# A change to a kernel

A Trainium2 kernel in raw Bass for eight cores. Each change is traced through the code before it is run; then its result is given, and at the end why.

## The inputs

From the reference program:

~~~python
kernel_name = 'mk_vit_tower_postln_d1_tok_img768_r4_0d0924'
~~~

The reference program's inputs, by name, type and shape, before any split over the cores:

~~~text
x: float32 [64, 3, 96, 96]
L0_tok_w: float32 [192, 3, 16, 16]
L0_tok_b: float32 [192]
L0_attn_ln_w: float32 [192]
L0_attn_ln_b: float32 [192]
L0_attn_mf_in_w: float32 [768, 192]
L0_attn_mf_conv_w: float32 [384, 4]
L0_attn_mf_conv_b: float32 [384]
L0_attn_mf_xproj_w: float32 [44, 384]
L0_attn_mf_dt_w: float32 [384, 12]
L0_attn_mf_dt_b: float32 [384]
L0_attn_mf_A_log: float32 [384, 16]
L0_attn_mf_D: float32 [384]
L0_attn_mf_out_w: float32 [192, 384]
L0_attn_mb_in_w: float32 [768, 192]
L0_attn_mb_conv_w: float32 [384, 4]
L0_attn_mb_conv_b: float32 [384]
L0_attn_mb_xproj_w: float32 [44, 384]
L0_attn_mb_dt_w: float32 [384, 12]
L0_attn_mb_dt_b: float32 [384]
L0_attn_mb_A_log: float32 [384, 16]
L0_attn_mb_D: float32 [384]
L0_attn_mb_out_w: float32 [192, 384]
L0_attn_proj_w: float32 [192, 384]
L0_attn_proj_b: float32 [192]
L0_ffn_phi: float32 [192, 64, 1]
L0_ffn_scale: float32 [1]
L0_ffn_w1: float32 [64, 192, 768]
L0_ffn_b1: float32 [64, 768]
L0_ffn_w2: float32 [64, 768, 192]
L0_ffn_b2: float32 [64, 192]
~~~

## The kernel

This version passes the check below. Parts that the changes do not touch are left out, as marked.

~~~python
import concourse.bass as bass
from concourse import mybir
from contextlib import ExitStack
F32, BF16 = mybir.dt.float32, mybir.dt.bfloat16
ALU = mybir.AluOpType
ACT = mybir.ActivationFunctionType
AX = mybir.AxisListType
CORES = 8
ALL_IMAGES, COLORS, SIDE, PATCH = 64, 3, 96, 16
GRID = SIDE // PATCH
M = GRID * GRID
IMAGES = ALL_IMAGES // CORES
T = IMAGES * M
PIXELS = COLORS * PATCH * PATCH
KC = PIXELS // 128
PIECES = 5
PIECE = (CORES - 1) * T // (PIECES - 1)
REST_RING = 3
HALVES = 2
D = 192
DH = D // 2
DI = 2 * D
# ... lines 23 to 29 stand in the diff
XD = SPLIT + DR
BLK = 2 * M
NBLK = T // BLK
EXPERTS, HID = 64, 768
HC = HID // 128
PAIRS = EXPERTS // 2
FOURS = EXPERTS // 4
W1_COLS = 3 * HID
W2_COLS = 2 * HC * D
PAIR_COLS = W1_COLS + W2_COLS
EARLY, MIDDLE, LATE = 7, 1, 3
SLOTS = EARLY + MIDDLE + LATE
# ... lines 42 to 47 left out
BANK = 512
# ... lines 49 to 51 left out
class Tally:
    def __init__(self, sem):
        self.sem, self.n = sem, 0
    def add(self, instruction):
        instruction.then_inc(self.sem, 1)
        self.n += 1
        return self.n
    def settle(self, engine, instruction):
        engine.wait_ge(self.sem, self.add(instruction))
def allocate(nc, stack, buffers, shapes, dtype=F32):
    for name, shape in shapes.items():
        buffers[name] = stack.enter_context(nc.sbuf_tensor(name, shape, dtype))[:]
def semaphores(nc, stack, names):
    return [stack.enter_context(nc.semaphore(name)) for name in names.split()]
def bank(mem, k, cols=BANK, rows=128, off=0):
    return mem.psum[0:rows, k * BANK + off:k * BANK + off + cols]
def two_banks(mem, k, cols, rows=128):
# ... lines 69 to 75 left out
def row_stats(nc, mem, ve, rows_of, made=None, first=1):
    for i in range(NBLK):
        if made and i % 2 == 0:
            ve.wait_ge(made, first + i // 2)
        last = nc.vector.bn_stats(mem.stats[:, i, :], rows_of(i))
    return last
def layernorm_scale(nc, mem, ve, chain, var_ready):
    for i in range(NBLK):
        last = nc.vector.bn_aggr(mem.moments[:, i, :], mem.stats[:, i, :])
    chain.settle(ve, last)
    nc.vector.tensor_scalar(mem.rstd, mem.moments[:, :, 1], 1e-5, None, ALU.add).then_inc(var_ready, 1)
# ... lines 87 to 96 left out
def hold_clock(nc, mem, k, count):
    for _ in range(count):
        nc.tensor.transpose(bank(mem, k, 128), mem.ident, mem.ident)
def load_w1(engine, mem, w, pair, loaded):
    slot = pair % W1_SLOTS
    engine.dma_start(mem.w1_slots[slot], w["experts"][pair][:, 0:W1_COLS]).then_inc(loaded.w1[slot], 16)
def load_w2(engine, mem, w, pair, loaded):
    slot = pair % SLOTS
    engine.dma_start(mem.w2_slots[slot], w["experts"][pair][:, W1_COLS:]).then_inc(loaded.w2[slot], 16)
# ... lines 106 to 108 left out
def patch_stage(nc, mem, w, loaded):
    with ExitStack() as stack:
# ... lines 111 to 127 left out
        def chunk_cols(p, half=None):
            step = KC // HALVES
            return slice(0, KC * tokens(p)) if half is None else slice(half * step * tokens(p), (half + 1) * step * tokens(p))
        def high(p, half=None):
            return upper_halves(mem.x[p][:, chunk_cols(p, half)])
        def rest(p, half=None):
            return mem.x_rest[p % REST_RING][:, chunk_cols(p, half)]
        def middle(p, half=None):
            return upper_halves(rest(p, half))
        def low(p, half=None):
# ... lines 138 to 143 left out
        with nc.Block() as block:
            @block.sync
            def _(sp):
# ... lines 147 to 156 left out
            def _(pool):
# ... lines 158 to 171 left out
            def _(act):
# ... lines 173 to 193 left out
                for half in range(2):
                    act.wait_ge(cols_made, half + 1)
                    nc.scalar.activation(mem.hT[:, half, :], bank(mem, 2 + half, T, DH), ACT.Identity,
                                         bias=mem.ln_b[:, half:half + 1], scale=mem.ln_w[:, half:half + 1]).then_inc(cols_kept, 1)
                act.wait_ge(cols_kept, 2)
            @block.vector
            def _(ve):
                chain = Tally(chain_sem)
                def split(p):
                    ve.wait_ge(x_loaded[p], 16)
                    if p >= REST_RING:
                        ve.wait_ge(acc_made, p - REST_RING + 1)
                    for half in range(HALVES):
                        raw = mem.x[p][:, chunk_cols(p, half)]
                        nc.vector.tensor_tensor(rest(p, half), raw, high(p, half), ALU.subtract).then_inc(rest_made, 1)
                    for half in range(HALVES):
                        ve.wait_ge(rest_made, HALVES * p + half + 1)
                        nc.vector.tensor_tensor(low(p, half), rest(p, half), middle(p, half), ALU.subtract).then_inc(low_made, 1)
# ... lines 212 to 231 left out
                for half in range(2):
                    raw, peak, scale, inverse = mem.tok_raw[:, half], *(x[:, half:half + 1] for x in (mem.wq_max, mem.wq_scale, mem.wq_inv))
# ... lines 234 to 279 left out
            def _(pe):
# ... lines 281 to 302 left out
                nc.tensor.matmul(bank(mem, 4, NARROW, BLK, WIDE), mem.wq_scale[0:NARROW, 1:2].broadcast_to([NARROW, BLK]),
                                 mem.ident[0:NARROW, 0:NARROW], start=False, stop=True, skip_group_check=True).then_inc(ws_made, 1)
# ... lines 305 to 323 left out
                for p in range(PIECES):
# ... lines 325 to 329 left out
                    for kind, of in enumerate((high, middle, low)):
                        if kind == 1:
                            pe.wait_ge(rest_made, HALVES * (p + 1))
# ... lines 333 to 342 left out
                nc.tensor.transpose(bank(mem, 6, 128, 1), mem.one_max, mem.ident).then_inc(spread, 1)
# ... lines 344 to 355 left out
                for half in range(2):
                    for i in range(NBLK):
                        last = nc.tensor.transpose(bank(mem, 2 + half, BLK, DH, i * BLK), mem.hn[:, i, half * DH:(half + 1) * DH],
                                                   mem.ident[0:BLK, 0:BLK])
# ... lines 360 to 386 stand in the diff
            return tile.rearrange("p (c t) -> p c t", c=CH)
        def images(tile):
# ... lines 389 to 398 stand in the diff
            return mem.psum[:, IN_BANK * BANK:IN_BANK * BANK + W]
        with nc.Block() as block:
            @block.sync
# ... lines 402 to 422 stand in the diff
                            at = (2 * d + part) * 2 * DI + col
                            last = nc.tensor.matmul(out, mem.in_wT[:, at:at + 128], mem.hT[:, part, :], start=part == 0, stop=part == 1)
                    elif kind == "xd":
                        pe.wait_ge(silu_done, (d + 1) * CH)
                        for k in range(CH):
                            at = (d * CH + k) * XD
                            last = nc.tensor.matmul(out[0:XD], mem.xproj_wT[:, at:at + XD], chunk(mem.u[d], k), start=k == 0, stop=k == CH - 1)
                    else:
# ... lines 431 to 437 stand in the diff
                    if u >= 1:
                        pe.wait_ge(in_made, u)
                    nc.tensor.matmul(bank(mem, B_BANK, T), mem.pick[:, n:n + 1].broadcast_to([SPLIT, 128]), mem.split[d],
                                     start=True, stop=True).then_inc(b_made, 1)
                def spread_c(u):
                    d, n = divmod(u, NS)
                    if u >= 1:
                        pe.wait_ge(c_kept, u)
                    nc.tensor.matmul(bank(mem, C_BANK, T), mem.pick[:, NS + n:NS + n + 1].broadcast_to([SPLIT, 128]), mem.split[d],
                                     start=True, stop=True).then_inc(c_made, 1)
                def add_y(u):
                    d, n = divmod(u, NS)
                    if u < UNITS - 1:
                        pe.wait_ge(z_made, u + 1)
# ... lines 452 to 465 stand in the diff
                def out_product(d, c, i):
                    pe.wait_ge(gated, 2 * d + (1 if c == 0 else 2))
                    step = nc.tensor.matmul(out_psum(i), mem.gated[d][:, c * T + i * BLK:c * T + (i + 1) * BLK],
# ... lines 469 to 471 left out
                def first_output(k):
                    if k < NBLK:
                        residual(k)
                    elif k < (1 + CH) * NBLK:
# ... lines 476 to 502 stand in the diff
                for k in range(NS - 3, (1 + CH) * NBLK):
                    first_output(k)
                for i in range(NBLK):
                    out_product(1, 0, i)
                for i in range(NBLK):
                    for c in range(1, CH):
                        step = out_product(1, c, i)
                    if i % 2 == 1:
                        step.then_inc(out_made, 1)
            @block.scalar
            def _(act):
                def start_conv(d, c):
                    act.wait_ge(made, job("u", d, c) + 1)
# ... lines 516 to 562 stand in the diff
                    act.wait_ge(c_made, u + 1)
                    if u >= C_ROWS:
# ... lines 565 to 620 stand in the diff
            def _(ve):
                chain, tap = Tally(ve_chain), Tally(tap_chain)
                def taps(d):
                    tap_at = [0] * CH
                    for c, k in ((0, 1), (0, 2), (1, 1), (0, 3), (1, 2), (2, 1), (1, 3), (2, 2), (2, 3)):
                        if k == 1:
                            ve.wait_ge(conv_started, d * CH + c + 1)
# ... lines 628 to 632 left out
                        step = nc.vector.scalar_tensor_tensor(tile[:, :, now], raw[:, :, then], mem.conv_w[:, at:at + 1],
                                                              tile[:, :, now], ALU.mult, ALU.add)
                        if k < 3:
                            tap_at[c] = tap.add(step)
                        else:
# ... lines 638 to 668 stand in the diff
                        ve.wait_ge((dtu0_ready, dtu1_ready)[d], 1)
                    ve.wait_ge(b_made, u + 1)
                    if u >= 1:
                        ve.wait_ge(scanned, u)
                    row = bank(mem, B_BANK, T).unsqueeze(1).broadcast_to([128, CH, T])
                    nc.vector.tensor_tensor(chunks(in_psum()), chunks(mem.dtu[d]), row, ALU.mult).then_inc(in_made, 1)
                def scan(u):
                    ve.wait_ge(in_made, u + 1)
                    ve.wait_ge(decayed, u + 1)
                    if u >= FLOWS:
                        d, n = divmod(u - FLOWS, NS)
                        if n == NS - 1:
# ... lines 681 to 719 stand in the diff
                ve.wait_ge(scanned, UNITS)
                ve.wait_ge(c_kept, UNITS)
                for c in range(CH):
                    tile = chunk(mem.flow[(UNITS - 1) % FLOWS], c)
                    nc.vector.tensor_tensor(tile, tile, mem.c_row[(UNITS - 1) % C_ROWS], ALU.mult).then_inc(last_z_made, 1)
# ... lines 725 to 734 left out
        last = nc.vector.tensor_copy(mem.xs[:, pairs, 2 * e, e * IMAGES:(e + 1) * IMAGES].rearrange("p n (a i) -> p n a i", i=2), wide[:, e, pairs])
# ... lines 736 to 739 left out
        half = slice(e * 64, (e + 1) * 64)
        last = nc.scalar.activation(mem.xs[half, pairs, 1, e * IMAGES:(e + 1) * IMAGES].rearrange("p n (a i) -> p n a i", i=2),
                                    narrow[half, pairs], ACT.Copy)
    return last
def route_stage(nc, mem, w, loaded):
    with ExitStack() as stack:
        (chain_sem, var_ready, std_ready, normed, xn_ready, xn_turned, xn_kept, l_made, lc_made,
         tok_shift, tok_exp, slot_shift, slot_exp, d_ready, d_turned, d_masked, mask_made, c_ready, xs_made) = semaphores(
# ... lines 748 to 752 left out
        lc_psum = bank(mem, 5, NBLK * EXPERTS, BLK).rearrange("p (a n) -> p a n", a=NBLK)
        d_psum = bank(mem, 6, NBLK * EXPERTS, BLK).rearrange("p (a n) -> p a n", a=NBLK)
        c_psum = bank(mem, C_TURNED_BANK, T, EXPERTS)
# ... lines 756 to 761 stand in the diff
                sp.wait_ge(xs_made, 1)
                load_w2(sp, mem, w, SLOTS - 1, loaded)
            @block.gpsimd
            def _(pool):
# ... lines 766 to 776 left out
            def _(ve):
                chain = Tally(chain_sem)
# ... lines 779 to 782 left out
                for i in range(NBLK):
                    nc.vector.tensor_scalar(mem.xn[:, i, :], sums(mem, i), mem.moments[:, i, 0:1], mem.norm[:, i:i + 1],
                                            ALU.subtract, ALU.mult).then_inc(xn_ready, 1)
# ... lines 786 to 796 left out
                nc.vector.tensor_tensor(eT, lT, over_tokens, ALU.subtract).then_inc(tok_shift, 1)
                ve.wait_ge(lc_made, 1)
                chain.settle(ve, nc.vector.tensor_reduce(mem.slot_stat, lc_psum, AX.X, ALU.max))
                nc.vector.tensor_tensor(lc_psum, lc_psum, over_slots, ALU.subtract).then_inc(slot_shift, 1)
# ... lines 801 to 803 left out
                nc.vector.tensor_tensor(eT, eT, over_tokens, ALU.mult).then_inc(d_ready, 1)
# ... lines 805 to 809 left out
                for i in range(2):
                    nc.vector.tensor_scalar(mem.d_pair[:, :, :, i, :], d_psum.rearrange("p a (n e) -> p a e n", e=2), mem.mask[:, i:i + 1],
                                            None, ALU.mult).then_inc(d_masked, 1)
                nc.vector.tensor_tensor(mem.c_soft, lc_psum, over_slots, ALU.mult).then_inc(c_ready, 1)
# ... lines 814 to 816 left out
            def _(act):
# ... lines 818 to 820 left out
                for half in range(2):
                    act.wait_ge(xn_turned, half + 1)
                    nc.scalar.activation(mem.xnT[:, half, :], turn_psum[half], ACT.Copy).then_inc(xn_kept, 1)
# ... lines 824 to 831 left out
            def _(pe):
# ... lines 833 to 870 left out
def expert_stage(nc, mem, w, out, loaded):
    with ExitStack() as stack:
# ... lines 873 to 877 left out
        with nc.Block() as block:
            @block.sync
            def _(sp):
# ... lines 881 to 902 left out
            def _(pe):
# ... lines 904 to 967 left out
                def bias():
# ... lines 969 to 988 left out
            def _(act):
# ... lines 990 to 994 left out
                def keep_ys(g):
# ... lines 996 to 998 left out
                    nc.scalar.activation(mem.ys, bank(mem, DOWN_BANK, D), ACT.Copy).then_inc(ys_kept, 1)
                lay_narrow(nc, mem, slice(2, PAIRS)).then_inc(narrow_laid, 1)
                nc.scalar.activation(mem.cT, bank(mem, C_TURNED_BANK, T, EXPERTS), ACT.Copy).then_inc(c_kept, 1)
# ... lines 1002 to 1009 left out
            def _(ve):
                chain = Tally(chain_sem)
                lay_wide(nc, mem, slice(2, PAIRS)).then_inc(wide_laid, 1)
                for g in range(FOURS):
# ... lines 1014 to 1020 left out
                    for hh in range(2):
                        for a in range(2):
# ... lines 1023 to 1025 left out
                            nc.vector.tensor_tensor(dst.rearrange("p t (e b) -> p t e b", e=2), src.rearrange("p t (e b) -> p t e b", e=2),
                                                    b1.unsqueeze(3).broadcast_to([128, 3, 2, IMAGES]), ALU.add).then_inc(biased, 1)
# ... lines 1028 to 1030 left out
                    nc.vector.tensor_tensor(mem.share.rearrange("p (b t) -> p b t", t=M), bank(mem, SHARE_BANK, T).rearrange("p (b t) -> p b t", t=M),
                                            mem.owner.unsqueeze(2).broadcast_to([128, IMAGES, M]), ALU.mult).then_inc(share_kept, 1)
# ... lines 1033 to 1035 left out
def build(nc, w, out):
    buffers = {}
    with ExitStack() as stack:
        buffers["psum"] = stack.enter_context(nc.psum_tensor("psum", [128, 8 * BANK], F32))[:]
# ... lines 1040 to 1047 left out
        size = KC * PIECE
        buffers["x_rest"] = [early[:, k * size:(k + 1) * size] for k in range(REST_RING)]
        lows = early[:, REST_RING * size:REST_RING * size + X_COLS // 2].bitcast(BF16)
        buffers["x_low"] = [lows[:, 0:KC * T]] + [lows[:, KC * (T + p * PIECE):KC * (T + (p + 1) * PIECE)] for p in range(PIECES - 1)]
        assert REST_RING * size + X_COLS // 2 <= EARLY * PAIR_COLS - X_COLS
        slots = [early[:, s * PAIR_COLS:(s + 1) * PAIR_COLS] for s in range(EARLY)]
# ... lines 1054 to 1060 stand in the diff
        assert 3 * W >= W1_COLS
        allocate(nc, mixer, buffers, {
# ... lines 1063 to 1069 stand in the diff
                "tok_raw": [128, 2, PIXELS], "packout": [DH, sum(PACKOUT.values())], "ones": [128, 128], "tok_ab": [128, 2],
                "wq_max": [128, 2], "wq_scale": [128, 2], "wq_inv": [128, 2], "f_max": [128, 2, PIECES - 1], "f_min": [128, 2, PIECES - 1],
                "ends": [128, 2, 2], "one_max": [128, 1], "own_peak": [BLK, 1], "top_max": [1, 1], "q_scale": [BLK, 1], "q_inv": [BLK, 1],
                "ws_row": [BLK, D], "b_row": [BLK, D], "h": [BLK, NBLK, D], "hn": [BLK, NBLK, D], "proj_bias": [BLK, D],
                "phi_sq": [DH, 2 * EXPERTS], "phi_n2": [DH, EXPERTS], "phi_scale": [DH, 1]})
# ... lines 1075 to 1090 stand in the diff
        buffers["xnT"] = last[0:DH, cut:cut + 2 * T].rearrange("p (h t) -> p h t", h=2)
        buffers["eT"] = last[0:EXPERTS, cut + 2 * T:cut + 3 * T]
        assert cut + 3 * T <= W2_COLS
        rows = buffers["rows"][0:BLK]
# ... lines 1095 to 1102 stand in the diff
            "ys": [128, D], "share": [128, T]})
        at = 0
        for name, cols in (("up_out", HID // 2), ("biased", HC * 32), ("hidden", HC * 32)):
# ... lines 1106 to 1108 left out
        mem = type("Memory", (), buffers)
        loaded = type("Loaded", (), {part: semaphores(nc, stack, " ".join(f"loaded_{part}_{s}" for s in range(W1_SLOTS)))
# ... lines 1111 to 1165 left out
~~~

## The check

Each version is built for the chip and then run in the instruction-level simulator with its race detector on. The run must end, and the outputs must be finite and agree with the reference within bounds. A version can fail by a data race, a semaphore race, a deadlock, NaN or inf, wrong values, a read of memory that it has not written, or a refusal by the build. The simulator fills memory that was never written with NaN and refuses most reads of bytes that still belong to an earlier tile.

## Change 1, to the kernel above

~~~diff
--- before.py
+++ after.py
@@ -23,7 +23,7 @@
 CH = DI // 128
 W = CH * T
 HALF = W // 2
-C_ROWS, FLOWS = 3, 3
+C_ROWS, DECAYS, FLOWS = 3, 3, 4
 NS, DR = 16, 12
 BC = 2 * NS
 SPLIT = 3 * BC
@@ -360,27 +360,30 @@
                     last.then_inc(cols_made, 1)
                 hold_clock(nc, mem, 7, 4)
 Y_BANK, B_BANK, C_BANK, IN_BANK = (0, 6), 2, 3, 4
-SKIP_UNITS = (8, 10, 12, 14)
-PRELUDE = ([("u", d, c) for d in range(2) for c in range(CH)] + [("z", 0, 0), ("z", 0, 1), ("xd", 0, 0), ("z", 0, 2)]
-           + [("dt", 0, c) for c in range(CH)] + [("z", 1, 0), ("xd", 1, 0), ("z", 1, 1), ("z", 1, 2)]
-           + [("dt", 1, c) for c in range(CH)])
-READERS = {("u", 0): "v", ("u", 1): "v", ("z", 0): "a", ("z", 1): "a", ("xd", 0): "v", ("xd", 1): "v", ("dt", 0): "av", ("dt", 1): "v"}
+PRELUDE = ([("u", d, c) for d in range(2) for c in range(CH)] + [("z", 0, 0), ("xd", 0, 0)] + [("dt", 0, c) for c in range(CH)])
+READERS = {"u": "v", "z": "a", "xd": "v", "dt": "av"}
+LAZY = ([("z", 0, 1), ("z", 0, 2), ("xd", 1, 0)] + [("dt", 1, c) for c in range(CH)] + [("z", 1, c) for c in range(CH)])
+LAZY_BANK = 6
+PE_LAZY = {3: (2,), 5: (3, 4), 6: (5,), 12: (6, 7), 13: (8,)}
+SKIP_UNITS = {8: (0, 0), 10: (0, 1), NS + 4: (1, 0), NS + 6: (1, 1)}
 def mixer_stage(nc, mem, w, loaded):
     with ExitStack() as stack:
-        (made, act_freed, ve_freed, conv_started, conv_done, tap_chain, silu_done, xd_kept, high_kept, split_ready, exp_done, err_done, less_error,
-         logged, sized, dt0_ready, dt1_ready, dtu0_ready, dtu1_ready, skip_ready, b_made, c_made, c_kept, decayed, in_made,
-         scanned, z_made, last_z_made, y_added, y_whole, zeroed, gated, out_made, ve_chain, rest_made) = semaphores(
+        (made, act_freed, ve_freed, lazy_made, lazy_freed, conv_started, conv_done, tap_chain, silu_done, xd_kept, high_kept, split_ready,
+         split_chain, exp_done, one_made, err_done, less_error, logged, sized, dt0_ready, dt1_ready, dtu0_ready, dtu1_ready, skip_ready,
+         b_made, c_made, c_kept, decayed, in_made, scanned, z_made, last_z_made, y_added, y_whole, zeroed, gate1_ready, gated, out_made,
+         ve_chain, rest_made) = semaphores(
             nc, stack, " ".join("m_" + x for x in (
-                "made act_freed ve_freed conv_started conv_done tap_chain silu xd_kept high_kept split_ready exp err less_error "
-                "logged sized dt0_ready dt1_ready dtu0_ready dtu1_ready skip b_made c_made c_kept decayed in_made "
-                "scanned z_made last_z y_added y_whole zeroed gated out_made ve_chain rest").split()))
+                "made act_freed ve_freed lazy_made lazy_freed conv_started conv_done tap_chain silu xd_kept high_kept split_ready "
+                "split_chain exp one_made err less_error logged sized dt0_ready dt1_ready dtu0_ready dtu1_ready skip "
+                "b_made c_made c_kept decayed in_made scanned z_made last_z y_added y_whole zeroed gate1 gated out_made "
+                "ve_chain rest").split()))
         UNITS = 2 * NS
         def job(*what):
             return PRELUDE.index(what)
         def job_bank(*what):
             return (job(*what) + 6) % 8
         def freed(j, engine):
-            return sum(engine in READERS[kind, d] for kind, d, _ in PRELUDE[:j + 1])
+            return sum(engine in READERS[kind] for kind, _, _ in PRELUDE[:j + 1])
         def chunk(tile, c):
             return tile[:, c * T:(c + 1) * T]
         def chunks(tile):
@@ -389,10 +392,13 @@
             return tile.rearrange("p (b t) -> p b t", t=M)
         def half(tile, a):
             return tile[:, a * HALF:(a + 1) * HALF]
-        def t_exp(d):
-            return mem.flow[2 * d]
-        def t_one(d):
-            return (mem.flow[1], mem.dtu[1])[d]
+        def lazy(*what):
+            return LAZY.index(what)
+        def lazy_bank(*what):
+            return bank(mem, LAZY_BANK + lazy(*what) % 2, T)
+        t_exp = (mem.flow[0], mem.gate[1])
+        t_one = (mem.flow[1], mem.dtu[1])
+        t_log = (mem.flow[2], mem.dtu[1])
         def out_psum(i):
             return bank(mem, i // 2, D, BLK, (i % 2) * D)
         def in_psum():
@@ -402,21 +408,15 @@
             def _(sp):
                 for pair in range(EARLY):
                     load_pair(sp, mem, w, pair, loaded)
-                sp.wait_ge(made, len(PRELUDE))
+                load_w1(sp, mem, w, SLOTS, loaded)
+                sp.wait_ge(lazy_made, len(LAZY))
                 for pair in range(EARLY, EARLY + MIDDLE):
                     load_pair(sp, mem, w, pair, loaded)
-                load_w1(sp, mem, w, SLOTS, loaded)
-                load_w2(sp, mem, w, EARLY + MIDDLE, loaded)
                 sp.wait_ge(gated, 2)
                 load_w1(sp, mem, w, EARLY + MIDDLE, loaded)
             @block.tensor
             def _(pe):
-                def project(j):
-                    kind, d, c = PRELUDE[j]
-                    if j >= 8:
-                        pe.wait_ge(act_freed, freed(j - 8, "a"))
-                        pe.wait_ge(ve_freed, freed(j - 8, "v"))
-                    out = bank(mem, job_bank(kind, d, c), T)
+                def product(out, kind, d, c):
                     if kind in "uz":
                         col = (c + (CH if kind == "z" else 0)) * 128
                         for part in range(2):
@@ -431,7 +431,16 @@
                         pe.wait_ge(xd_kept, d + 1)
                         last = nc.tensor.matmul(out, mem.dt_wT[SPLIT:XD, d * DI + c * 128:d * DI + (c + 1) * 128], mem.xd[d][SPLIT:XD],
                                                 start=True, stop=True)
-                    last.then_inc(made, 1)
+                    return last
+                def project(j):
+                    if j >= 8:
+                        pe.wait_ge(act_freed, freed(j - 8, "a"))
+                        pe.wait_ge(ve_freed, freed(j - 8, "v"))
+                    product(bank(mem, job_bank(*PRELUDE[j]), T), *PRELUDE[j]).then_inc(made, 1)
+                def project_lazy(k):
+                    if k >= 2:
+                        pe.wait_ge(lazy_freed, k - 1)
+                    product(lazy_bank(*LAZY[k]), *LAZY[k]).then_inc(lazy_made, 1)
                 def spread_b(u):
                     d, n = divmod(u, NS)
                     pe.wait_ge(split_ready, d + 1)
@@ -452,14 +461,14 @@
                     for a in range(2):
                         if u == UNITS - 1:
                             pe.wait_ge(last_z_made, CH - 1 + a)
-                        last = nc.tensor.matmul(bank(mem, Y_BANK[d] + a, HALF), mem.ident, half(mem.flow[u % FLOWS], a), start=u == 0, stop=n == NS - 1)
+                        last = nc.tensor.matmul(bank(mem, Y_BANK[d] + a, HALF), mem.ident, half(mem.flow[u % FLOWS], a), start=n == 0, stop=n == NS - 1)
                         if n == NS - 1:
                             last.then_inc(y_whole, 1)
                     if n < NS - 1:
                         last.then_inc(y_added, 1)
                 def add_skip(d, a):
                     pe.wait_ge(skip_ready, d * CH + CH - 1 + a)
-                    nc.tensor.matmul(bank(mem, Y_BANK[d] + a, HALF), mem.ident, half(mem.gated[d], a), start=d == 1, stop=False)
+                    nc.tensor.matmul(bank(mem, Y_BANK[d] + a, HALF), mem.ident, half(mem.gated[d], a), start=False, stop=False)
                 def residual(i):
                     pe.wait_ge(gated, 1)
                     nc.tensor.matmul(out_psum(i), mem.ident[0:BLK, 0:BLK], mem.h2[:, i, :], start=i % 2 == 0, stop=False, skip_group_check=True)
@@ -476,27 +485,27 @@
                         out_product(0, *divmod(k - NBLK, NBLK))
                 for j in range(len(PRELUDE)):
                     project(j)
-                pe.wait_ge(act_freed, freed(job("z", 1, CH - 1), "a"))
-                hold_clock(nc, mem, job_bank("z", 1, CH - 1), 40)
-                pe.wait_ge(act_freed, freed(job("z", 1, 1), "a"))
-                pe.wait_ge(ve_freed, freed(job("z", 1, 1), "v"))
+                for c in range(2):
+                    pe.wait_ge(act_freed, freed(job("dt", 0, c), "a"))
+                    pe.wait_ge(ve_freed, freed(job("dt", 0, c), "v"))
+                    project_lazy(c)
                 spread_b(0)
                 spread_c(0)
-                hold_clock(nc, mem, job_bank("z", 1, CH - 1), 30)
                 for u in range(UNITS):
                     if u + 1 < UNITS:
                         spread_b(u + 1)
+                        spread_c(u + 1)
+                    for k in PE_LAZY.get(u, ()):
+                        project_lazy(k)
                     if u == 1:
                         pe.wait_ge(act_freed, freed(len(PRELUDE) - 1, "a"))
                         pe.wait_ge(ve_freed, freed(len(PRELUDE) - 1, "v"))
-                    if u + 1 < UNITS:
-                        spread_c(u + 1)
+                    if u == NS + 1:
+                        pe.wait_ge(lazy_freed, len(LAZY))
                     if u > 0:
                         add_y(u - 1)
                     if u in SKIP_UNITS:
-                        add_skip(*divmod(SKIP_UNITS.index(u), 2))
-                    if u == 5:
-                        hold_clock(nc, mem, Y_BANK[1], 4)
+                        add_skip(*SKIP_UNITS[u])
                     if NS + 1 < u < UNITS - 1:
                         first_output(u - NS - 2)
                 add_y(UNITS - 1)
@@ -516,47 +525,70 @@
                     nc.scalar.activation(chunk(mem.u[d], c), bank(mem, job_bank("u", d, c), T), ACT.Identity,
                                          bias=mem.conv_b[:, d * CH + c:d * CH + c + 1],
                                          scale=mem.conv_w[:, (d * CH + c) * 4 + 3:(d * CH + c) * 4 + 4]).then_inc(conv_started, 1)
-                def silu_channels(d):
-                    for c in range(CH):
-                        act.wait_ge(conv_done, d * CH + c + 1)
-                        nc.scalar.activation(chunk(mem.u[d], c), chunk(mem.u[d], c), ACT.Silu).then_inc(silu_done, 1)
+                def silu_channel(d, c):
+                    act.wait_ge(conv_done, d * CH + c + 1)
+                    nc.scalar.activation(chunk(mem.u[d], c), chunk(mem.u[d], c), ACT.Silu).then_inc(silu_done, 1)
                 def silu_gate(d, c):
-                    act.wait_ge(made, job("z", d, c) + 1)
-                    nc.scalar.activation(chunk(mem.gate[d], c), bank(mem, job_bank("z", d, c), T), ACT.Silu).then_inc(act_freed, 1)
+                    if (d, c) == (0, 0):
+                        act.wait_ge(made, job("z", 0, 0) + 1)
+                        nc.scalar.activation(chunk(mem.gate[0], 0), bank(mem, job_bank("z", 0, 0), T), ACT.Silu).then_inc(act_freed, 1)
+                    else:
+                        act.wait_ge(lazy_made, lazy("z", d, c) + 1)
+                        nc.scalar.activation(chunk(mem.gate[d], c), lazy_bank("z", d, c), ACT.Silu).then_inc(lazy_freed, 1)
+                def keep_z(c):
+                    act.wait_ge(lazy_made, lazy("z", 1, c) + 1)
+                    act.wait_ge(less_error, 1)
+                    nc.scalar.activation(chunk(mem.gate[1], c), lazy_bank("z", 1, c), ACT.Copy).then_inc(lazy_freed, 1)
+                def silu_kept():
+                    act.wait_ge(lazy_freed, len(LAZY))
+                    nc.scalar.activation(mem.gate[1], mem.gate[1], ACT.Silu).then_inc(gate1_ready, 1)
                 def keep_xd(d):
-                    act.wait_ge(made, job("xd", d, 0) + 1)
-                    xd_psum = bank(mem, job_bank("xd", d, 0), T, XD)
+                    if d == 0:
+                        act.wait_ge(made, job("xd", 0, 0) + 1)
+                        xd_psum = bank(mem, job_bank("xd", 0, 0), T, XD)
+                    else:
+                        act.wait_ge(lazy_made, lazy("xd", 1, 0) + 1)
+                        xd_psum = lazy_bank("xd", 1, 0)[0:XD]
                     nc.scalar.activation(mem.xd[d][SPLIT:XD], xd_psum[SPLIT:XD], ACT.Copy).then_inc(xd_kept, 1)
                     nc.scalar.activation(mem.split[d], xd_psum[0:SPLIT], ACT.Copy).then_inc(high_kept, 1)
+                    if d == 1:
+                        nc.scalar.activation(mem.xd[1][0:SPLIT], xd_psum[0:SPLIT], ACT.Copy).then_inc(lazy_freed, 1)
                 def skip(d, c):
                     act.wait_ge((dtu0_ready, dtu1_ready)[d], 1)
                     nc.scalar.activation(chunk(mem.gated[d], c), chunk(mem.u[d], c), ACT.Copy,
                                          scale=mem.d_skip[:, d * CH + c:d * CH + c + 1]).then_inc(skip_ready, 1)
-                def sizes():
-                    for c in range(CH):
-                        act.wait_ge(made, job("dt", 0, c) + 1)
-                        nc.scalar.activation(chunk(t_exp(0), c), bank(mem, job_bank("dt", 0, c), T), ACT.Abs,
-                                             bias=mem.dt_b[:, c:c + 1]).then_inc(act_freed, 1)
+                def size(c):
+                    act.wait_ge(made, job("dt", 0, c) + 1)
+                    nc.scalar.activation(chunk(t_exp[0], c), bank(mem, job_bank("dt", 0, c), T), ACT.Abs,
+                                         bias=mem.dt_b[:, c:c + 1]).then_inc(act_freed, 1)
+                def size_and_rest(c):
+                    act.wait_ge(lazy_made, lazy("dt", 1, c) + 1)
+                    dt_psum, bias = lazy_bank("dt", 1, c), mem.dt_b[:, CH + c:CH + c + 1]
+                    nc.scalar.activation(chunk(t_exp[1], c), dt_psum, ACT.Abs, bias=bias).then_inc(sized, 1)
+                    nc.scalar.activation(chunk(mem.dt[1], c), dt_psum, ACT.Relu, bias=bias).then_inc(lazy_freed, 1)
                 def exp_sizes(d):
                     if d == 0:
                         act.wait_ge(act_freed, freed(job("dt", 0, CH - 1), "a"))
                     else:
                         act.wait_ge(sized, CH)
-                    nc.scalar.activation(t_exp(d), t_exp(d), ACT.Exp, scale=(-1.0, 1.0)[d]).then_inc(exp_done, 1)
+                    nc.scalar.activation(t_exp[d], t_exp[d], ACT.Exp, scale=-1.0).then_inc(exp_done, 1)
                 def log_sizes(d):
-                    act.wait_ge(err_done, d + 1)
-                    nc.scalar.activation(t_one(d), t_one(d), ACT.Ln).then_inc(logged, 1)
+                    if d == 0:
+                        act.wait_ge(one_made, 1)
+                    else:
+                        act.wait_ge(err_done, 1)
+                    nc.scalar.activation(t_log[d], t_one[d], ACT.Ln).then_inc(logged, 1)
                 def decay(u):
                     d, n = divmod(u, NS)
                     act.wait_ge((dt0_ready, dt1_ready)[d], 1)
-                    if n < 2:
-                        act.wait_ge(zeroed, 2 * d + n + 1)
+                    if n < DECAYS:
+                        act.wait_ge(zeroed, DECAYS * d + n + 1)
                     live = slice(1, M) if d == 0 else slice(0, M - 1)
-                    if u >= 2:
-                        act.wait_ge(scanned, u - 1)
+                    if u >= DECAYS:
+                        act.wait_ge(scanned, u - DECAYS + 1)
                     for c in range(CH):
                         at = (d * CH + c) * NS + n
-                        last = nc.scalar.activation(images(chunk(mem.decay[u % 2], c))[:, :, live], images(chunk(mem.dt[d], c))[:, :, live],
+                        last = nc.scalar.activation(images(chunk(mem.decay[u % DECAYS], c))[:, :, live], images(chunk(mem.dt[d], c))[:, :, live],
                                                     ACT.Exp, scale=mem.a_neg[:, at:at + 1])
                     last.then_inc(decayed, 1)
                 def keep_c(u):
@@ -565,56 +597,102 @@
                         act.wait_ge(z_made, u - C_ROWS + 1)
                     nc.scalar.activation(mem.c_row[u % C_ROWS], bank(mem, C_BANK, T), ACT.Copy).then_inc(c_kept, 1)
                 act.preload_act_table(ACT.Silu)
-                for d in range(2):
-                    for c in range(CH):
-                        start_conv(d, c)
-                silu_channels(0)
+                for c in range(CH):
+                    start_conv(0, c)
+                start_conv(1, 0)
+                silu_channel(0, 0)
+                start_conv(1, 1)
+                silu_channel(0, 1)
+                silu_channel(0, 2)
+                start_conv(1, 2)
                 silu_gate(0, 0)
-                silu_gate(0, 1)
                 keep_xd(0)
-                silu_gate(0, 2)
-                silu_channels(1)
-                sizes()
-                silu_gate(1, 0)
-                keep_xd(1)
-                silu_gate(1, 1)
-                silu_gate(1, 2)
                 act.preload_act_table(ACT.Exp)
+                for c in range(CH):
+                    size(c)
                 exp_sizes(0)
-                exp_sizes(1)
-                nc.scalar.activation(mem.dt[1], mem.dt[1], ACT.Relu).then_inc(rest_made, 1)
-                for d in range(2):
-                    log_sizes(d)
+                act.preload_act_table(ACT.Ln)
+                log_sizes(0)
+                act.preload_act_table(ACT.Exp)
                 decay(0)
+                decay(1)
                 for u in range(UNITS):
-                    if u < UNITS - 1:
-                        decay(u + 1)
                     keep_c(u)
-                    if 6 <= u < 6 + 2 * CH:
-                        skip(*divmod(u - 6, CH))
+                    if u + 2 < UNITS:
+                        decay(u + 2)
+                    if u == 1:
+                        for c in range(CH):
+                            silu_channel(1, c)
+                        silu_gate(0, 1)
+                        silu_gate(0, 2)
+                        act.preload_act_table(ACT.Exp)
+                    if 2 <= u < 2 + CH:
+                        skip(0, u - 2)
+                    if u == 4:
+                        keep_xd(1)
+                    if u == 6:
+                        size_and_rest(0)
+                        size_and_rest(1)
+                    if u == 7:
+                        size_and_rest(2)
+                        exp_sizes(1)
+                    if u == 10:
+                        act.preload_act_table(ACT.Ln)
+                        log_sizes(1)
+                        act.preload_act_table(ACT.Exp)
+                    if u == 13:
+                        keep_z(0)
+                        keep_z(1)
+                    if u == 14:
+                        keep_z(2)
+                    if NS <= u < NS + CH:
+                        skip(1, u - NS)
+                    if u == NS + 5:
+                        silu_kept()
+                        act.preload_act_table(ACT.Exp)
                 act.preload_act_table(ACT.Sqrt)
             @block.gpsimd
             def _(pool):
+                chain = Tally(split_chain)
+                mid, low = slice(BC, 2 * BC), slice(2 * BC, SPLIT)
                 def z(u):
                     pool.wait_ge(scanned, u + 1)
+                    if NS - DECAYS <= u < NS:
+                        nc.gpsimd.memset(images(mem.decay[u % DECAYS])[:, :, M - 1:M], 0.0).then_inc(zeroed, 1)
                     pool.wait_ge(c_kept, u + 1)
                     nc.gpsimd.tensor_tensor(chunks(mem.flow[u % FLOWS]), chunks(mem.flow[u % FLOWS]),
                                             mem.c_row[u % C_ROWS].unsqueeze(1).broadcast_to([128, CH, T]), ALU.mult).then_inc(z_made, 1)
-                for k in range(2):
+                def lower_parts(d):
+                    nc.gpsimd.tensor_copy(mem.split[d][mid], mem.xd[d][mid])
+                    chain.settle(pool, nc.gpsimd.tensor_copy(mem.split[d][low], mem.xd[d][low]))
+                    nc.gpsimd.tensor_tensor(mem.split[d][low], mem.xd[d][low], mem.split[d][low], ALU.subtract).then_inc(split_ready, 1)
+                for k in range(DECAYS):
                     nc.gpsimd.memset(images(mem.decay[k])[:, :, 0:1], 0.0).then_inc(zeroed, 1)
-                for d in range(2):
-                    pool.wait_ge(err_done, d + 1)
-                    if d == 0:
-                        pool.wait_ge(ve_freed, freed(job("dt", 0, CH - 1), "v"))
-                    else:
-                        pool.wait_ge(rest_made, 1)
-                    nc.gpsimd.tensor_tensor(mem.dt[d], mem.dt[d], t_exp(d), ALU.subtract).then_inc(less_error, 1)
-                pool.wait_ge(logged, 2)
-                pool.wait_ge(less_error, 2)
-                nc.gpsimd.tensor_tensor(mem.dt[1], mem.dt[1], t_one(1), ALU.add).then_inc(dt1_ready, 1)
+                pool.wait_ge(ve_freed, freed(job("xd", 0, 0), "v"))
+                lower_parts(0)
                 for u in range(UNITS - 1):
                     z(u)
-                    if u == 4:
+                    if u == 5:
+                        pool.wait_ge(high_kept, 2)
+                        pool.wait_ge(lazy_freed, lazy("xd", 1, 0) + 1)
+                        chain.settle(pool, nc.gpsimd.tensor_tensor(mem.xd[1][0:SPLIT], mem.xd[1][0:SPLIT], mem.split[1], ALU.subtract))
+                    if u == 6:
+                        lower_parts(1)
+                    if u == 7:
+                        pool.wait_ge(exp_done, 2)
+                        nc.gpsimd.tensor_scalar(t_one[1], t_exp[1], 1.0, None, ALU.add).then_inc(one_made, 1)
+                    if u == 8:
+                        pool.wait_ge(one_made, 2)
+                        nc.gpsimd.scalar_tensor_tensor(t_exp[1], t_one[1], 1.0, t_exp[1], ALU.subtract, ALU.subtract).then_inc(err_done, 1)
+                    if u == 9:
+                        pool.wait_ge(err_done, 1)
+                        pool.wait_ge(lazy_freed, lazy("dt", 1, CH - 1) + 1)
+                        nc.gpsimd.tensor_tensor(mem.dt[1], mem.dt[1], t_exp[1], ALU.subtract).then_inc(less_error, 1)
+                    if u == 11:
+                        pool.wait_ge(logged, 2)
+                        pool.wait_ge(less_error, 1)
+                        nc.gpsimd.tensor_tensor(mem.dt[1], mem.dt[1], t_log[1], ALU.add).then_inc(dt1_ready, 1)
+                    if u == 12:
                         pool.wait_ge(dt1_ready, 1)
                         nc.gpsimd.tensor_tensor(mem.dtu[1], mem.dt[1], mem.u[1], ALU.mult).then_inc(dtu1_ready, 1)
             @block.vector
@@ -638,31 +716,26 @@
                             step.then_inc(conv_done, 1)
                             ve.wait_ge(conv_done, d * CH + c + 1)
                             ve.sem_inc(ve_freed, 1)
-                def split_rest(d):
-                    mid, low = slice(BC, 2 * BC), slice(2 * BC, SPLIT)
-                    ve.wait_ge(high_kept, d + 1)
-                    nc.vector.tensor_tensor(mem.xd[d][0:SPLIT], bank(mem, job_bank("xd", d, 0), T, SPLIT), mem.split[d],
+                def split_rest():
+                    ve.wait_ge(high_kept, 1)
+                    nc.vector.tensor_tensor(mem.xd[0][0:SPLIT], bank(mem, job_bank("xd", 0, 0), T, SPLIT), mem.split[0],
                                             ALU.subtract).then_inc(ve_freed, 1)
-                    ve.wait_ge(ve_freed, freed(job("xd", d, 0), "v"))
-                    nc.vector.tensor_copy(mem.split[d][mid], mem.xd[d][mid])
-                    chain.settle(ve, nc.vector.tensor_copy(mem.split[d][low], mem.xd[d][low]))
-                    nc.vector.tensor_tensor(mem.split[d][low], mem.xd[d][low], mem.split[d][low], ALU.subtract).then_inc(split_ready, 1)
-                def biased_size(c):
-                    ve.wait_ge(made, job("dt", 1, c) + 1)
-                    nc.vector.tensor_scalar(chunk(mem.dt[1], c), bank(mem, job_bank("dt", 1, c), T), mem.dt_b[:, CH + c:CH + c + 1], None,
-                                            ALU.add).then_inc(ve_freed, 1)
-                def less_size(c):
-                    ve.wait_ge(ve_freed, freed(job("dt", 1, c), "v"))
-                    nc.vector.scalar_tensor_tensor(chunk(t_exp(1), c), chunk(mem.dt[1], c), -1.0, chunk(mem.dt[1], c),
-                                                   ALU.mult, ALU.min).then_inc(sized, 1)
                 def rest_of_size(c):
-                    ve.wait_ge(act_freed, freed(job("dt", 0, c), "a"))
+                    ve.wait_ge(made, job("dt", 0, c) + 1)
                     nc.vector.tensor_scalar(chunk(mem.dt[0], c), bank(mem, job_bank("dt", 0, c), T), mem.dt_b[:, c:c + 1], 0.0,
                                             ALU.add, ALU.max).then_inc(ve_freed, 1)
-                def one_plus_exp(d):
-                    ve.wait_ge(exp_done, d + 1)
-                    chain.settle(ve, nc.vector.tensor_scalar(t_one(d), t_exp(d), 1.0, None, ALU.add))
-                    nc.vector.scalar_tensor_tensor(t_exp(d), t_one(d), 1.0, t_exp(d), ALU.subtract, ALU.subtract).then_inc(err_done, 1)
+                def steps():
+                    ve.wait_ge(exp_done, 1)
+                    nc.vector.tensor_scalar(t_one[0], t_exp[0], 1.0, None, ALU.add).then_inc(one_made, 1)
+                    ve.wait_ge(one_made, 1)
+                    chain.settle(ve, nc.vector.scalar_tensor_tensor(t_exp[0], t_one[0], 1.0, t_exp[0], ALU.subtract, ALU.subtract))
+                    ve.wait_ge(ve_freed, freed(job("dt", 0, CH - 1), "v"))
+                    chain.settle(ve, nc.vector.tensor_tensor(mem.dt[0], mem.dt[0], t_exp[0], ALU.subtract))
+                    ve.wait_ge(logged, 1)
+                    nc.vector.tensor_tensor(mem.dt[0], mem.dt[0], t_log[0], ALU.add).then_inc(dt0_ready, 1)
+                    ve.wait_ge(split_ready, 1)
+                    ve.wait_ge(dt0_ready, 1)
+                    nc.vector.tensor_tensor(mem.dtu[0], mem.dt[0], mem.u[0], ALU.mult).then_inc(dtu0_ready, 1)
                 def state_in(u):
                     d, n = divmod(u, NS)
                     if n == 0:
@@ -681,39 +754,25 @@
                             ve.wait_ge(y_whole, 2)
                         else:
                             ve.wait_ge(y_added, u - FLOWS + 1 - d)
-                    if u == 2:
-                        ve.wait_ge(dt1_ready, 1)
                     order = slice(None, None, 1) if u < NS else slice(W - 1, None, -1)
                     tile = mem.flow[u % FLOWS]
-                    nc.vector.tensor_tensor_scan(tile[:, order], mem.decay[u % 2][:, order], in_psum()[:, order], 0.0,
+                    nc.vector.tensor_tensor_scan(tile[:, order], mem.decay[u % DECAYS][:, order], in_psum()[:, order], 0.0,
                                                  ALU.mult, ALU.add).then_inc(scanned, 1)
                 def gate(d, a):
                     ve.wait_ge(y_whole, 2 * d + a + 1)
+                    if d == 0:
+                        ve.wait_ge(lazy_freed, lazy("z", 0, CH - 1) + 1)
+                    else:
+                        ve.wait_ge(gate1_ready, 1)
                     nc.vector.tensor_tensor(half(mem.gated[d], a), bank(mem, Y_BANK[d] + a, HALF), half(mem.gate[d], a), ALU.mult).then_inc(gated, 1)
                 taps(0)
                 taps(1)
-                split_rest(0)
+                split_rest()
                 for c in range(CH):
                     rest_of_size(c)
-                split_rest(1)
-                biased_size(0)
-                biased_size(1)
-                less_size(0)
-                biased_size(2)
-                less_size(1)
-                less_size(2)
-                one_plus_exp(0)
-                one_plus_exp(1)
-                ve.wait_ge(logged, 1)
-                ve.wait_ge(less_error, 1)
-                nc.vector.tensor_tensor(mem.dt[0], mem.dt[0], t_one(0), ALU.add).then_inc(dt0_ready, 1)
-                ve.wait_ge(dt0_ready, 1)
-                nc.vector.tensor_tensor(mem.dtu[0], mem.dt[0], mem.u[0], ALU.mult).then_inc(dtu0_ready, 1)
+                steps()
                 for u in range(UNITS):
                     state_in(u)
-                    if u in (NS - 1, NS):
-                        ve.wait_ge(scanned, u)
-                        nc.vector.memset(images(mem.decay[(u - 1) % 2])[:, :, M - 1:M], 0.0).then_inc(zeroed, 1)
                     scan(u)
                     if u in (NS + 2, NS + 3):
                         gate(0, u - NS - 2)
@@ -756,6 +815,7 @@
         with nc.Block() as block:
             @block.sync
             def _(sp):
+                load_w2(sp, mem, w, EARLY + MIDDLE, loaded)
                 for pair in range(EARLY + MIDDLE + 1, SLOTS - 1):
                     load_pair(sp, mem, w, pair, loaded)
                 load_w1(sp, mem, w, SLOTS - 1, loaded)
@@ -1054,7 +1114,7 @@
         with ExitStack() as prelude:
             allocate(nc, prelude, buffers, {"pack96": [DH, sum(PACK96.values())], "dt_wT": [XD, 2 * DI], "hT": [DH, 2, T]})
             buffers |= parts(buffers["pack96"], PACK96)
-        allocate(nc, stack, buffers, {"middle_slot": [128, MIDDLE * PAIR_COLS], "w1_slot": [128, W1_COLS], "w2_slot": [128, W2_COLS]})
+        allocate(nc, stack, buffers, {"middle_slot": [128, MIDDLE * PAIR_COLS], "w1_slot": [128, W1_COLS]})
         slots += [buffers["middle_slot"]]
         mixer = stack.enter_context(ExitStack())
         allocate(nc, mixer, buffers, {"dt0": [128, W], "dtu0": [128, W], "gate0": [128, W]})
@@ -1063,7 +1123,6 @@
             "pack128": [128, sum(PACK128.values())], "a_neg": [128, 2 * CH * NS], "mix_wT": [128, 2, CH, D], "dtu1": [128, W]})
         allocate(nc, mixer, buffers, {"pick": [SPLIT, BC]}, BF16)
         buffers |= parts(buffers["pack128"], PACK128)
-        buffers["xd"] = [buffers["dtu0"][0:XD, d * T:(d + 1) * T] for d in range(2)]
         buffers["xproj_wT"] = buffers["dtu1"][:, 0:2 * CH * XD]
         with ExitStack() as before:
             allocate(nc, before, buffers, {
@@ -1075,16 +1134,16 @@
             allocate(nc, before, buffers, {"tok_wT": [128, KC, D]}, BF16)
             buffers |= parts(buffers["packout"], PACKOUT)
         with ExitStack() as during:
-            names = ("u0", "u1", "decay0", "decay1", *(f"flow{i}" for i in range(FLOWS)), "dt1", "gate1")
-            allocate(nc, during, buffers, {**{x: [128, W] for x in names}, **{f"c_row{i}": [128, T] for i in range(C_ROWS)}})
+            names = ("u0", "u1", "decay0", "decay1", "flow0", "flow1", "flow2", "flow3", "dt1", "gate1", "decay2")
+            allocate(nc, during, buffers, {**{x: [128, W] for x in names}, **{f"c_row{i}": [128, T] for i in range(C_ROWS)}, "xd1": [XD, T]})
+            buffers["xd"] = [buffers["dtu0"][0:XD, 0:T], buffers["xd1"]]
             allocate(nc, during, buffers, {"split0": [SPLIT, T], "split1": [SPLIT, T]}, BF16)
-        for x, n in (("u", 2), ("decay", 2), ("flow", FLOWS), ("dt", 2), ("dtu", 2), ("gate", 2), ("c_row", C_ROWS), ("split", 2)):
+        for x, n in (("u", 2), ("decay", DECAYS), ("flow", FLOWS), ("dt", 2), ("dtu", 2), ("gate", 2), ("c_row", C_ROWS), ("split", 2)):
             buffers[x] = [buffers[f"{x}{i}"] for i in range(n)]
         buffers["gated"] = buffers["u"]
         mixer.close()
-        late = stack.enter_context(nc.sbuf_tensor("late_slots", [128, W1_COLS + (LATE - 1) * PAIR_COLS], F32))[:]
-        late_w1, late = late[:, 0:W1_COLS], late[:, W1_COLS:]
-        slots += [None] + [late[:, s * PAIR_COLS:(s + 1) * PAIR_COLS] for s in range(LATE - 1)]
+        late = stack.enter_context(nc.sbuf_tensor("late_slots", [128, LATE * PAIR_COLS], F32))[:]
+        slots += [late[:, s * PAIR_COLS:(s + 1) * PAIR_COLS] for s in range(LATE)]
         last = slots[SLOTS - 1][:, W1_COLS:]
         cut = NBLK * D
         buffers["xn"] = last[0:BLK, 0:cut].rearrange("p (i d) -> p i d", i=NBLK)
@@ -1095,8 +1154,8 @@
         cut = NBLK * EXPERTS
         buffers["c_soft"] = rows[:, 0:cut].rearrange("p (i n) -> p i n", i=NBLK)
         buffers["d_pair"] = rows[:, cut:cut + NBLK * 4 * PAIRS].rearrange("p (i e b n) -> p i e b n", i=NBLK, e=2, b=2)
-        buffers["w1_slots"] = [late_w1 if slot is None else slot[:, 0:W1_COLS] for slot in slots] + [buffers["w1_slot"]]
-        buffers["w2_slots"] = [buffers["w2_slot"] if slot is None else slot[:, W1_COLS:] for slot in slots]
+        buffers["w1_slots"] = [slot[:, 0:W1_COLS] for slot in slots] + [buffers["w1_slot"]]
+        buffers["w2_slots"] = [slot[:, W1_COLS:] for slot in slots]
         allocate(nc, stack, buffers, {
             "xs": [128, PAIRS, 3, 2 * IMAGES], "cT": [EXPERTS, T], "mask": [BLK, 2], "owner4": [128, 4, IMAGES], "owner2": [128, 2, IMAGES],
             "owner": [128, IMAGES], "norm": [BLK, NBLK], "tok_stat": [EXPERTS, IMAGES], "slot_stat": [BLK, NBLK],
~~~

### Trace

1. Hunks in order.
   - Constants: `DECAYS = 3`, `FLOWS = 4`.
   - `PRELUDE` shrinks to 11 jobs, and `LAZY` has 9 jobs on banks 6 and 7. `SKIP_UNITS` and the semaphore list change.
   - `t_exp` is re-aliased, and `t_log` is added.
   - Sync: `load_w1(SLOTS)` moves to the front, and the wait becomes `lazy_made` 9.
   - PE: `project_lazy`, Y start flags, clock holds removed.
   - ACT: new interleaving, `size_and_rest`, `keep_z`, `silu_kept`.
   - Pool: `lower_parts`, decay memsets, direction-1 softplus.
   - DVE: `split_rest`, `rest_of_size`, `steps`, `gate`.
   - Route: w2 load. Allocation: `w2_slot` removed, `decay2`, `flow3` and `xd1` added.

2. Semaphore names: the tuple holds 40 names and the joined strings hold 40, in matching order. Closed.

3. Space. `w2_slot` frees 2304*4 = 9216 B. `flow3` and `decay2` add 2*864*4 = 6912 B and `xd1` adds 288*4 = 1152 B. Net is -1152 B. `late_slots` grows by 9216 B after the mixer closes, which the removed slot pays for. Closed.

4. Prelude banks are (j+6)%8: u in 6,7,0,1,2,3; z00 in 4; xd0 in 5; dt0 in 6,7,0. `freed` gives act: z00=1, dt0=2,3,4; and ve: u=1..6, xd=7, dt0=8,9,10. Job 8 waits ve 1, job 9 ve 2, job 10 ve 3: the u banks are drained first.

5. Lazy jobs. 0 and 1 go to banks 6 and 7 after act 2/ve 8 and act 3/ve 9. Job k waits `lazy_freed >= k-1`.
   - PE u=3, job 2 needs 1: ACT at u=1 gives `silu_gate(0, 1)`. It also needs `silu_done` 6, from the same ACT trip.
   - u=5, jobs 3 and 4 need 2 and 3: `keep_xd(1)` at ACT u=4, whose `lazy_made` 3 came at PE u=3.
   - u=6, job 5 needs 4: `size_and_rest(0)` at ACT u=6, with `lazy_made` 4 from PE u=5.
   - u=13, job 8 needs 7: `keep_z(0)` at ACT u=13, while `spread_c(14)` precedes it with `c_kept` 14.
   No cycle. At u=17 `pe.wait_ge(lazy_freed, len(LAZY))` precedes `add_y(16)` on banks 6 and 7.

6. Decay edges. Pool memsets column M-1 at u=13,14,15, on decay[1], [2], [0], with `zeroed` 4,5,6. `decay(16)`, (17), (18) use indices 1,2,0 and wait 4,5,6. The memset follows `scanned` 14, 15, 16. `decay(16)` at ACT u=14 needs z(13) only up to its memset, which precedes the `c_kept` wait. It needs `dt1_ready`, given at Pool u=11. No cycle.

7. Flow reuse. `scan(4)` waits `y_added` 1. `scan(19)` waits `y_whole` 2. `scan(20)` has d=1 and waits 20-4+1-1=16, namely 15 increments plus `add_y(16)`. `c_row` waits `z_made` u-2. Correct.

8. Direction-1 softplus. Pool writes `t_one[1]` = dtu1 after `exp_done` 2. dtu1 also holds `xproj_wT`, last read by lazy job 2, which precedes the dt1 jobs on PE, whose matmuls complete in order. `gate[1]` as `t_exp[1]` is last read before `less_error` 1, and `keep_z` waits for that. `one_made` is incremented by DVE, then by Pool, whose increment needs `exp_done` 2, issued by ACT after `log_sizes(0)`; DVE's own wait for 1 precedes `dt0_ready`, which gates `decay(0)` on ACT. Ordered.

9. Direction-0 aliases. Ln reads flow1 and writes flow2; `scan(1)` follows `logged` 1. xd0 lies in dtu0, and `ve.wait_ge(split_ready, 1)` precedes the dtu0 write. PE's read of xd0 is covered by `made` 11. Closed.

10. Can the early `load_w1(sp, mem, w, SLOTS, loaded)` hit hT? `middle_slot` covers 4608 columns from the prelude base. in_wT, dt_wT and hT take 3072+768+576=4416 if in_wT is in `PACK96`. The rest of `PACK96` is left out, so this stays undecided. The middle slot itself waits for `lazy_made` 9, after the last read of hT.

11. Y start flags: `start=n == 0` begins banks 0/1 at `add_y(0)` and banks 6/7 at `add_y(16)`; skips come at units 8,10 and 20,22 with `start=False`. `gate(0, a)` waits `lazy_freed` 2 and `gate(1, a)` waits `gate1_ready`. Good.

12. Who reads the dt0 banks? ACT: `act.wait_ge(made, job("dt", 0, c) + 1)`, then an Abs read of `job_bank("dt", 0, c)`. DVE formerly began `rest_of_size` with `ve.wait_ge(act_freed, freed(job("dt", 0, c), "a"))`, so it read after ACT. Now it has `ve.wait_ge(made, job("dt", 0, c) + 1)`. For c=0 both wait for made 9 and read bank 6, partitions 0 to 127; for c=1 made 10 and bank 7; for c=2 made 11 and bank 0.
   Does an earlier edge order them? Before c=0, ACT has `keep_xd(0)` and a table load; DVE has `split_rest` after `high_kept` 1. Neither waits for the other's dt0 read. `exp_done`, the next ACT-to-DVE edge, is waited for only in `steps()`, after all three reads. Nothing orders them.
   The Trainium skill's PSUM page says ScalarE and VectorE reading one bank and quadrant together collide, reads against reads included, with mostly wrong data. The suspicion stands.

13. Can timing keep them apart? ACT's table load may let DVE start first, but three ACT reads and three DVE reads over 288 columns each follow closely, and PE releases later jobs to both with one `made` increment. Luck of timing is not an order. Other shared banks retain theirs: taps wait for `conv_started`, `split_rest` for `high_kept`, and both lazy dt1 readers are on ACT.

14. Remaining: Pool `scalar_tensor_tensor` works on SBUF only; the Trainium skill does not say whether Pool refuses it. `lower_parts` settles the low copy before reading it back, and its slices start at partitions 32 and 64. No fault shown.

15. Forecast: the lost ACT-before-DVE order in `rest_of_size` on banks 6, 7 and 0 is the one fault found, and it comes before the first scan. The expected report is a PSUM bank conflict. Doubt remains because both accesses are reads of the same finished data; a detector that ignores read pairs would let the version pass, since the handshakes traced close.

Verdict before the run: it fails with a data race (chance of passing: 42 in 100).

### Result

The version was refused by the build.

~~~text
ValueError: I-1484: Engine Pool is invalid for TensorScalarPtr instruction. Must be DVE. A scalar_tensor_tensor runs only on the Vector engine (DVE), and the compiler refuses the program. Use nc.vector.scalar_tensor_tensor
  line 1221, in kernel: build(nc, w, out)
  line 1172, in build: mixer_stage(nc, mem, w, loaded)
  line 654, in mixer_stage: @block.gpsimd
  line 686, in _: nc.gpsimd.scalar_tensor_tensor(t_exp[1], t_one[1], 1.0, t_exp[1], ALU.subtract, ALU.subtract).then_inc(err_done, 1)
~~~

## Trying a fix

The build refuses `nc.gpsimd.scalar_tensor_tensor` at line 686: the error on I-1484 allows that instruction only on DVE. The change set this off by moving direction 1's error term to Pool at `u == 8`. The term is (t_one - 1) - t_exp, and `t_one[1]` must survive for `log_sizes(1)`, so splitting it into Pool instructions needs another buffer. A DVE instruction needs none, but must follow `one_made` 2 and precede `err_done` 1, for which Pool waits at `u == 9` and ACT at `u == 10`. It is the only printed Pool call of this kind. Separately, step 12's fault is real on the chip: ACT and DVE may read banks 6, 7 and 0 together, so `rest_of_size` needs its former `act_freed` waits for 2, 3 and 4.

~~~diff
--- before.py
+++ after.py
@@ -682,7 +682,4 @@
                         pool.wait_ge(exp_done, 2)
                         nc.gpsimd.tensor_scalar(t_one[1], t_exp[1], 1.0, None, ALU.add).then_inc(one_made, 1)
-                    if u == 8:
-                        pool.wait_ge(one_made, 2)
-                        nc.gpsimd.scalar_tensor_tensor(t_exp[1], t_one[1], 1.0, t_exp[1], ALU.subtract, ALU.subtract).then_inc(err_done, 1)
                     if u == 9:
                         pool.wait_ge(err_done, 1)
@@ -722,5 +719,5 @@
                                             ALU.subtract).then_inc(ve_freed, 1)
                 def rest_of_size(c):
-                    ve.wait_ge(made, job("dt", 0, c) + 1)
+                    ve.wait_ge(act_freed, freed(job("dt", 0, c), "a"))
                     nc.vector.tensor_scalar(chunk(mem.dt[0], c), bank(mem, job_bank("dt", 0, c), T), mem.dt_b[:, c:c + 1], 0.0,
                                             ALU.add, ALU.max).then_inc(ve_freed, 1)
@@ -775,4 +772,7 @@
                     state_in(u)
                     scan(u)
+                    if u == 9:
+                        ve.wait_ge(one_made, 2)
+                        nc.vector.scalar_tensor_tensor(t_exp[1], t_one[1], 1.0, t_exp[1], ALU.subtract, ALU.subtract).then_inc(err_done, 1)
                     if u in (NS + 2, NS + 3):
                         gate(0, u - NS - 2)
~~~

DVE accepts the instruction. After `scan(9)` its wait needs Pool's `z(7)` and ACT's exponential at `u == 7`, neither of which needs a later scan. Pool then finds `err_done` 1 at `u == 9`, so no cycle appears and the increment count stays one. The restored waits depend only on ACT's `size(c)`, which needs nothing from DVE after `taps(0)`. No memory is added. The remaining risk is a fault hidden by the refusal, above all in left-out lines such as `PACK96` and its extent beside `w1_slot`. Chance of passing: 77 in 100.

The patched version failed with a data race.

~~~text
RaceCondition: Serialization hazard (Pool instruction with Q7 core 2 writing SBUF partitions 32-47 then Pool instruction with Q7 core 0 writing SBUF partitions 32-47): the earlier instruction is Pool instruction #17 and engine Pool is only synchronized with Pool instructions through #14 when the current instruction issues; two Q7 cores both reading, or both writing, the same 16 SBUF partitions at the same time can corrupt data and hang the Pool engine (seen on trn2 hardware). Make the Pool engine wait for the earlier instruction's completion before it issues the current one.
Earlier instruction:
I-1440 :  PL Memset out=[dt.float32@decay2_set:[[864, 128], [36, 24]]] mode=Const constant=0  update:S[m_zeroed]++1
Current instruction:
I-1442 :  PL TensorCopy wait:S[m_ve_freed]>=7 out=[dt.bfloat16@split0_set+9216:[[288, 32], [1, 288]]] in=[dt.float32@dtu0_set+27648:[[864, 32], [1, 288]]] 
~~~

### A second try, on top of the first

The build refusal is gone, and no race is reported for the moved DVE instruction. A fault that it hid now shows. Core 2 serves partitions 32-47 in the full-width memset I-1440, but core 0 serves them in I-1442, the middle copy of `lower_parts(0)`, which starts at partition 32. The wait for `ve_freed` 7 covers no memset. Moving `lower_parts` onto Pool set this off. `lower_parts(1)` slips likewise behind `z(6)`, and its last subtraction, starting at 64, stands unsettled before full-width `z(7)`. A repair must wait for completion at each switch of start partition: `zeroed` 3 before the first call, `z_made` 7 before the second, and `split_ready` d + 1 after each. Inside `lower_parts`, middle and low touch different partitions, and both low operations start at 64.

~~~diff
--- before.py
+++ after.py
@@ -667,6 +667,8 @@
                     chain.settle(pool, nc.gpsimd.tensor_copy(mem.split[d][low], mem.xd[d][low]))
                     nc.gpsimd.tensor_tensor(mem.split[d][low], mem.xd[d][low], mem.split[d][low], ALU.subtract).then_inc(split_ready, 1)
+                    pool.wait_ge(split_ready, d + 1)
                 for k in range(DECAYS):
                     nc.gpsimd.memset(images(mem.decay[k])[:, :, 0:1], 0.0).then_inc(zeroed, 1)
+                pool.wait_ge(zeroed, DECAYS)
                 pool.wait_ge(ve_freed, freed(job("xd", 0, 0), "v"))
                 lower_parts(0)
@@ -678,4 +680,5 @@
                         chain.settle(pool, nc.gpsimd.tensor_tensor(mem.xd[1][0:SPLIT], mem.xd[1][0:SPLIT], mem.split[1], ALU.subtract))
                     if u == 6:
+                        pool.wait_ge(z_made, u + 1)
                         lower_parts(1)
                     if u == 7:
~~~

All added waits count increments that Pool has itself already issued: three memsets, seven `z` products, and one or two `split_ready` increments. They cannot form a cycle and change no total. The subtraction at `u == 5` starts at partition 0 like `z`, so each core keeps its partitions there. The run stopped before the scans, so later handshakes, the DVE error term and the aliases of left-out `PACK96` columns remain untested. Chance of passing: 80 in 100.

The patched version passed the check.

The last run confirms that the patch cures the engine fault and the core-sharing race; the patched version was not run on a chip. It gives up the error term's place on Pool. No run tested the `act_freed` or later Pool waits alone. "Needs another buffer" is false: `mem.dt[1]` can first take in `t_exp[1]`, with other rounding. "`split_ready` d + 1 after each" is unneeded for d = 0: `z(0)` waits for `scan(0)`, which follows DVE's `ve.wait_ge(split_ready, 1)`.

## Why change 1 failed

The compiler's own message decides the first fault: it limits the instruction to one engine, so operands, waits and order play no part. Before the change `one_plus_exp` issued it on `nc.vector`.

The second fault rests on how Pool shares out its work. Its cores are counted from the operand's start partition, and nothing in Pool's program order holds one core back for another. Two Pool instructions with different starts can therefore put two cores on the same 16 partitions at once, a real hazard on trn2. Before the change `split_rest` made these partial-partition copies on VectorE, and the printed Pool instructions of this stage all started at partition 0.

On a chip. The build refuses this version, so no program exists and nothing reaches a chip.

The trace in hindsight. Step 14 went wrong twice. It left open whether Pool accepts `scalar_tensor_tensor` and then wrote "No fault shown". The printed code issued that operation as `nc.vector.scalar_tensor_tensor` in `taps`, in the removed `less_size` and `one_plus_exp`, and in `steps()`; the `nc.gpsimd` form was the one use on a new engine. That only raises the question; the compiler's rule answers it.

The same step saw that the slices of `lower_parts` "start at partitions 32 and 64" and checked only the settled low copy. It did not compare those starts with the full-width memsets and `z` products around them. The first try's run then showed the race.

Steps 12 and 13 named the lost order between ScalarE and VectorE reads of the dt0 banks. The PSUM page of the Trainium skill supports it, and the patched version restores the wait, but no run tested that fault alone. Step 15 called it "the one fault found" and expected a PSUM bank conflict; that forecast missed both faults that the runs reported. The counts in steps 2 and 3 hold.

To carry over. When a change moves arithmetic from VectorE to Pool, first check each moved instruction against the engines that the compiler accepts for it: `scalar_tensor_tensor` is accepted on DVE only. Then compare start partitions along the Pool stream, and where one differs from that of any earlier instruction, both reading or both writing shared partitions, look for a wait that covers that instruction's completion, or an explicit drain, between the two.
